# A change to a kernel

A Trainium2 kernel in raw Bass. Each change is traced through the code before it is run; then its result is given, and at the end why.

## The inputs

From the reference program:

~~~python
kernel_name = 'mk_decoder_preln_d1_seqx_r4_5ef8a4'
~~~

The reference program's inputs, by name, type and shape:

~~~text
x: float32 [16, 256, 512]
ctx_2048: float32 [16, 256, 512]
L0_attn_wq: float32 [512, 512]
L0_attn_wk: float32 [32, 512]
L0_attn_wv: float32 [32, 512]
L0_attn_wo: float32 [512, 512]
L0_attn_k_compress_w: float32 [8, 32]
L0_attn_v_compress_w: float32 [8, 32]
L0_attn_k_decompress_w: float32 [32, 8]
L0_attn_v_decompress_w: float32 [32, 8]
L0_xattn_w: float32 [512]
L0_xattn_u: float32 [512]
L0_ffn_w_gate: float32 [2048, 512]
L0_ffn_w_up: float32 [2048, 512]
L0_ffn_w_down: float32 [512, 2048]
L0_ffn_ln_weight: float32 [2048]
~~~

## The kernel

This version passes the check below. Parts that the changes do not touch are left out, as marked.

~~~python
import numpy as np
import concourse.bass as bass
from concourse import mybir
from concourse.alu_op_type import AluOpType as ALU
fp32 = mybir.dt.float32
bf16 = mybir.dt.bfloat16
ACT = mybir.ActivationFunctionType
AX = mybir.AxisListType
B, S, D = 16, 256, 512
H, HD, MLA = 16, 32, 8
I = 2048
P = 128
NT = S // P
NC = D // P
NI = I // P
BLK = 64
QW = 3 * BLK
QE = HD + 1
QP = 3 * QE
SUM = HD + 1
ROUNDS = 2 * NC
FN = 512
NF = I // FN
MAGIC = 12582912.0
LN_EPS, RMS_EPS, QUANT_EPS, SUM_EPS = 1e-5, 1e-6, 1e-5, 1e-8
U_BOUND = 80.0
class Event:
    def __init__(self, nc, name, per=1, unit=1):
        self.sem, self.per, self.unit = nc.alloc_semaphore(name), per, unit
    def at(self, b, k=None):
        return self.unit * (self.per * b + (self.per if k is None else k + 1))
def build(nc, a, out, scratch, kv_scratch):
    def sb(name, shape, dt=fp32):
        return nc.alloc_sbuf_tensor(name, shape, dt)
    ident = sb("ident", [P, P])
    ident_bf = sb("ident_bf", [P, P], bf16)
    cos_q = sb("cos_q", [P, NT, HD])
# ... lines 38 to 45 stand in the diff
    wq_sb = sb("wq_sb", [P, NC, D])
    wo_sb = sb("wo_sb", [P, NC, D])
    wkv_sb = sb("wkv_sb", [P, NC, 3 * HD])
    squeeze = sb("squeeze", [3 * HD, 2 * MLA])
    grow_k = sb("grow_k", [2 * MLA, P])
    grow_v = sb("grow_v", [2 * MLA, HD])
    w_up_gate = sb("w_up_gate", [P, 2, NC, I], bf16)
    w_down = sb("w_down", [P, NI, D], bf16)
    lnw = sb("lnw", [P, I])
# ... lines 55 to 58 left out
    abs_sums = sb("abs_sums", [P, 3, NC])
    abs_sum = sb("abs_sum", [P, 3])
    abs_tot = sb("abs_tot", [P, 3])
    w_mean = sb("w_mean", [P, 3])
    w_scale = sb("w_scale", [P, 3])
    ext = sb("ext", [P, 4, B])
# ... lines 65 to 78 left out
    prob = sb("prob", [P, 2, NT, 2, QW])
    rec = sb("rec", [P, NT * H * 2])
    tok = sb("tok", [P, NT, D])
    att_all = sb("att_all", [P, NT * H * 2 * SUM])
    att = att_all[:, :].rearrange("p (n e) -> p n e", e=SUM)
    att_heads = att.rearrange("p (t h s) e -> p t h (s e)", t=NT, h=H)
    q_rope, q_sin = [att_all[:, k * NT * H * QE:(k + 1) * NT * H * QE].rearrange("p (t h e) -> p t h e", t=NT, e=QE)
                     for k in (0, 1)]
# ... lines 87 to 131 stand in the diff
        return bank[k][:, :].rearrange("p (c s) -> p c s", c=c)
    sc = {n: wkv_s[:, k, :] for k, n in enumerate(("grow", "neg_grow", "decay", "u", "h", "neg_h"))}
    both = (0, 1)
# ... lines 135 to 158 stand in the diff
    kv_grid, v_set = event("kv_grid", 5), event("v_set", 3)
    roped, parts_cut = event("roped", 4 * NT), event("parts_cut", 6 * NT)
    scored, prob_set = event("scored", 2 * ROUNDS), event("prob_set", 2 * ROUNDS)
    summed, att_out = event("summed", ROUNDS), event("att_out", 2 * ROUNDS)
    blended, heads_made, heads_out, wo_made = [
        event(n, k) for n, k in (("blended", 5), ("heads_made", NT), ("heads_out", NT), ("wo_made", NT))]
    x1_set, x1_bn, x1_mv, x1_var, x1_rstd, x1_norm = [
        event(n, k) for n, k in (("x1_set", NT), ("x1_bn", NT), ("x1_mv", NT), ("x1_var", 1), ("x1_rstd", 1),
                                 ("x1_norm", NT))]
# ... lines 168 to 172 left out
        event(n, k) for n, k in (("y_T", NT), ("x2_set", NT), ("x2_bn", NT), ("x2_mv", NT), ("x2_var", 1),
                                 ("x2_rstd", 1))]
    f_norm, f_peak, f_deq, f_scale, f_square, f_scaled, f_quant = [
        event(n, k) for n, k in (("f_norm", NT), ("f_peak", 3), ("f_deq", 2), ("f_scale", 1), ("f_square", 2),
                                 ("f_scaled", NT), ("f_quant", NT))]
# ... lines 178 to 180 left out
    sq_sum, ms_set, h_norm, h_peak, h_scale, h_quant = [
        event(n, k * NT) for n, k in (("sq_sum", 1), ("ms_set", 3), ("h_norm", 1), ("h_peak", 1), ("h_scale", 4),
                                      ("h_quant", 2))]
    hid_made, hid_out, down_made, out_set = [
        event(n, k * NT) for n, k in (("hid_made", 2), ("hid_out", 2), ("down_made", 1), ("out_set", 1))]
    def sq_before(t, n):
# ... lines 187 to 212 stand in the diff
            sy.dma_start(xT, scratch[b]).then_inc(xT_loaded.sem, 16)
            if b:
                sy.wait_ge(summed.sem, summed.at(b - 1))
            sy.dma_start(kv_b[:, :], kv_scratch[b]).then_inc(kv_loaded.sem, 16)
            if b:
                sy.wait_ge(ctx_T.sem, ctx_T.at(b - 1))
            sy.dma_start(ctx_b[:, :, :], a["ctx"][b].rearrange("(t p) d -> p t d", p=P)).then_inc(ctx_loaded.sem, 16)
        def load_residual(b):
            if b:
                sy.wait_ge(x2_set.sem, x2_set.at(b - 1))
            sy.dma_start(x1[:, :, :], a["x"][b].rearrange("(t p) d -> p t d", p=P)).then_inc(res_loaded.sem, 16)
        def hand_over(f):
            if f:
                for t in range(NT):
                    sy.wait_ge(out_stored[t].sem, out_stored[t].at(f - 1))
            sy.wait_ge(x2_set.sem, x2_set.at(f))
            sy.dma_start(x2[:, :, :], x2_new[:, :, :]).then_inc(x2_handed.sem, 16)
# ... lines 230 to 239 stand in the diff
                att_loads(b)
            if f >= 0:
                hand_over(f)
# ... lines 243 to 248 stand in the diff
            sy.wait_ge(out_stored[t].sem, out_stored[t].at(B - 1))
    def tensor_program(te):
        def transposed(src, k0, done):
            for c in range(NC):
                for t in range(NT):
# ... lines 254 to 295 stand in the diff
                if b:
                    te.wait_ge(exp_set.sem, exp_set.at(b - 1))
            for c in range(NC):
                last = te.matmul(bank[2 + t][:, :], xT[:, c, t * P:(t + 1) * P], wq_sb[:, c, :],
                                 start=c == 0, stop=c == NC - 1)
            last.then_inc(q_made.sem, 1)
# ... lines 302 to 406 left out
        def hidden_T(f, t):
# ... lines 408 to 412 left out
            for k in range(2):
                b = (4 if t == 0 else 0) + k
                for c in range(NI // 2):
                    src = hid_q[:, t, (k * NI // 2 + c) * P:(k * NI // 2 + c + 1) * P]
                    last = te.transpose(bank_bf[b][:, c * P:(c + 1) * P], src, ident_bf[:, :])
                last.then_inc(hid_made.sem, 1)
        def down(f, t):
            if t and f + 1 < B:
                te.wait_ge(x2_set.sem, x2_set.at(f + 1, 0))
            for c in range(NI):
                if c % (NI // 2) == 0:
                    te.wait_ge(hid_out.sem, hid_out.at(f, 2 * t + c // (NI // 2)))
                last = te.matmul(bank[(4, 6)[t]][:, :], hid_T[:, t, c, :], w_down[:, c, :],
# ... lines 426 to 438 stand in the diff
                queries(b, 0)
            if do_ffn:
                gate_up(f, 0, 3)
            if do_att:
# ... lines 443 to 484 left out
            if do_att:
                heads(b)
                attention_out(b)
            if do_wkv:
# ... lines 489 to 494 stand in the diff
            if do_att:
                wkv_keys(b)
    def scalar_program(se):
        for dst, src in ((ident, "ident"), (rope_kv, "rope_kv"), (squeeze, "squeeze"), (grow_k, "grow_k"),
# ... lines 499 to 532 stand in the diff
            se.activation(sc["decay"], sc["decay"], ACT.Exp).then_inc(wkv_tabs.sem, 1)
            for c in range(NC):
                se.activation(decay_tab[:, c, :], steps_t[:, 0, :], ACT.Exp, scale=sc["neg_grow"][:, c:c + 1],
                              bias=sc["neg_h"][:, c:c + 1]).then_inc(wkv_tabs.sem, 1)
# ... lines 537 to 552 stand in the diff
                se.wait_ge(table_set.sem, 3 * i + k)
            se.activation(warm[:, :], ln_eps[:, 0:1], function).then_inc(table_set.sem, 1)
        def set_values(b):
# ... lines 556 to 558 left out
            for part, lo, hi in ((0, 0, BLK), (1, 0, P), (2, BLK, P)):
                se.activation(v_win[lo:hi, :, part, 0:HD], v_q[lo:hi, :, :], ACT.Identity,
                              scale=grid[lo:hi, 0, 1:2], bias=grid[lo:hi, 2, 1:2]).then_inc(v_set.sem, 1)
# ... lines 562 to 597 left out
        def silu(f, t, n):
# ... lines 599 to 603 left out
            se.activation(gated[:, n % 2, :], bank[4 + 2 * (NF * t + n) % 3][:, :], ACT.Silu,
                          scale=deq[:, 0, t:t + 1]).then_inc(silu_set.sem, 1)
        def squares(f, t, n):
            se.wait_ge(hid_set.sem, hid_set.at(f, NF * t + n))
            se.activation(gated[:, n % 2, :], hid[:, n % 2, :], ACT.Square,
                          accum_out=fs[:, t, n:n + 1]).then_inc(sq_set.sem, 1)
        def keep_hidden(f, t):
            for k in range(2):
                if f:
                    se.wait_ge(down_made.sem, down_made.at(f - 1, t))
                se.wait_ge(hid_made.sem, hid_made.at(f, 2 * t + k))
# ... lines 615 to 622 stand in the diff
            do_att, do_wkv, do_ffn = b < B, 0 <= w < B, f >= 0
# ... lines 624 to 630 stand in the diff
                silu(f, 0, 3)
# ... lines 632 to 650 left out
            if do_att:
# ... lines 652 to 659 stand in the diff
                for r in range(2, ROUNDS):
# ... lines 661 to 666 stand in the diff
                keep_heads(b)
            if do_wkv:
                keep_tokens(w)
            if do_att:
# ... lines 671 to 678 left out
            if 0 <= ahead < B:
                squares(ahead, 0, 1)
    def vector_program(ve):
        ve.memset(minus_half[:, :], -0.5).then_inc(eps_set.sem, 1)
        ve.memset(rms_eps[:, :], RMS_EPS).then_inc(eps_set.sem, 1)
# ... lines 684 to 737 stand in the diff
            ve.tensor_scalar(sc["grow"], w_, 0.0, None, ALU.max).then_inc(wkv_const.sem, 1)
            ve.wait_ge(wkv_const.sem, wkv_const.at(0, 0))
            ve.tensor_scalar(sc["neg_grow"], sc["grow"], -1.0, None, ALU.mult).then_inc(wkv_const.sem, 1)
# ... lines 741 to 743 left out
            ve.tensor_scalar(sc["h"], sc["u"], 0.5, None, ALU.mult).then_inc(wkv_const.sem, 1)
            ve.tensor_scalar(sc["neg_h"], sc["u"], -0.5, None, ALU.mult).then_inc(wkv_const.sem, 1)
            ve.memset(v_win[:, :, :, :], 0.0).then_inc(win_set.sem, 1)
            ve.wait_ge(win_set.sem, win_set.at(0, 0))
# ... lines 748 to 764 stand in the diff
                grid_set.sem, 1)
            ve.wait_ge(grid_set.sem, grid_set.at(0, 0))
            ve.tensor_scalar(grid[:, 0, :], grid[:, 0, :], 1.0 / 255.0, None, ALU.mult).then_inc(grid_set.sem, 1)
            ve.tensor_scalar(grid[:, 2, :], both_ext[:, 1, :], -1.0, None, ALU.mult).then_inc(grid_set.sem, 1)
            ve.wait_ge(grid_set.sem, grid_set.at(0, 2))
            ve.reciprocal(grid[:, 1, :], grid[:, 0, :]).then_inc(grid_set.sem, 1)
            ve.tensor_scalar(k_scale[:, :], grid[:, 0, 0:1], float(1.0 / np.sqrt(HD)), None, ALU.mult).then_inc(
                grid_set.sem, 1)
            ve.wait_ge(grid_set.sem, grid_set.at(0, 4))
# ... lines 774 to 790 stand in the diff
            ve.wait_ge(bn.sem, bn.at(b))
            ve.memset(spare[:, :], 0.0)
            for t in range(NT):
                ve.bn_aggr(mv[:, t, :], st[:, t, :]).then_inc(mv_done.sem, 1)
        def normalise(name, src, dst, done):
            st, mv, rs = stats[name]
# ... lines 797 to 867 left out
                ve.bn_stats(stats["att"][0][:, t, :], x1[:, t, :]).then_inc(x1_bn.sem, 1)
# ... lines 869 to 903 left out
                ve.bn_stats(stats["wkv"][0][:, t, :], x2_new[:, t, :]).then_inc(x2_bn.sem, 1)
# ... lines 905 to 966 left out
        def hidden_quantise(f, t):
# ... lines 968 to 973 left out
            ve.tensor_scalar(hid_q[:, t, :], hid_w[:, t, :], MAGIC, MAGIC, ALU.add, ALU.subtract).then_inc(
                h_quant.sem, 1)
        def output(f, t):
            ve.wait_ge(down_made.sem, down_made.at(f, t))
# ... lines 978 to 986 stand in the diff
            if do_att:
# ... lines 988 to 999 left out
            if do_ffn:
                hidden(f, 1, 0)
# ... lines 1002 to 1007 stand in the diff
# ... lines 1008 to 1013 left out
            if do_wkv:
# ... lines 1015 to 1020 stand in the diff
# ... lines 1021 to 1038 left out
            if 0 <= ahead < B:
                hidden(ahead, 0, 0)
                hidden(ahead, 0, 1)
    def pool_program(ge):
# ... lines 1043 to 1073 stand in the diff
        def weights(w, k):
            dst, src, by = ((G, E, decay_tab), (Gv, Ev, decay_tab), (E, E, bonus_tab), (Ev, Ev, bonus_tab))[k]
# ... lines 1076 to 1080 left out
            ge.tensor_tensor(dst[:, :, :], src[:, :, :], by[:, :, :], op=ALU.mult).then_inc(weighed.sem, 1)
# ... lines 1082 to 1095 left out
            ge.tensor_tensor(c["rstd"], c["ms"], minus_half[:, 0:1], op=ALU.pow).then_inc(ms_set.sem, 1)
# ... lines 1097 to 1100 left out
        def add_states(w):
            ge.wait_ge(weighed.sem, weighed.at(w, 3))
            for k in (0, 1):
                cs = slice(2 * k, 2 * k + 2)
                ge.wait_ge(state_set.sem, state_set.at(w, NC))
                ge.tensor_tensor(E[:, cs, :], E[:, cs, :], den_state[:, cs, 0:S], op=ALU.add).then_inc(den_set.sem, 1)
            ge.wait_ge(state_set.sem, state_set.at(w))
            ge.tensor_tensor(Ev[:, :, :], Ev[:, :, :], num_state[:, :, 0:S], op=ALU.add).then_inc(num_set.sem, 1)
        def outputs(w, k):
            cs = slice(2 * k, 2 * k + 2)
            ge.wait_ge(inv_set.sem, inv_set.at(w, k))
# ... lines 1112 to 1122 stand in the diff
                weights(w, 0)
# ... lines 1124 to 1145 left out
            if do_wkv:
# ... lines 1147 to 1152 stand in the diff
    sync_program(nc.sync)
# ... lines 1154 to 1184 left out
    squeeze = np.zeros((3 * HD, 2 * MLA), np.float32)
# ... lines 1186 to 1188 left out
    grow_k = np.zeros((2 * MLA, P), np.float32)
    grow_v = np.zeros((2 * MLA, HD), np.float32)
# ... lines 1191 to 1208 left out
    scratch = nc.dram_tensor("x_norm_T", (B, P, NC, S), fp32).ap()
    kv_scratch = nc.dram_tensor("k_v_raw", (B, P, S + NT * HD), fp32).ap()
# ... lines 1211 to 1213 left out
~~~

## The check

Each version is built for the chip and then run in the instruction-level simulator with its race detector on. The run must end, and the outputs must be finite and agree with the reference within bounds. A version can fail by a data race, a semaphore race, a deadlock, NaN or inf, wrong values, a read of memory that it has not written, or a refusal by the build. The simulator fills memory that was never written with NaN and refuses most reads of bytes that still belong to an earlier tile.

## Change 1, to the kernel above

~~~diff
--- before.py
+++ after.py
@@ -38,8 +38,8 @@
     sin_q = sb("sin_q", [P, NT, HD])
     rope_kv = sb("rope_kv", [3 * HD, S])
     blend = sb("blend", [P, NT * H * 2])
-    minus_half = sb("minus_half", [P, 2])
-    ln_eps = sb("ln_eps", [P, 2])
+    minus_half = sb("minus_half", [P, 2 * NT])
+    ln_eps = sb("ln_eps", [P, 2 * NT])
     rms_eps = sb("rms_eps", [P, 1])
     spare = sb("spare", [P, 1])
     warm = sb("warm", [P, 1])
@@ -87,45 +87,51 @@
     q_parts = [flat[:, 0:H * QP // 2].bitcast(bf16).rearrange("p (h n e) -> p h n e", h=H, n=3)
                for flat in (tok[:, :, :].rearrange("p t d -> p (t d)"),
                             prob[:, :, :, :, :].rearrange("p a b c q -> p (a b c q)"))]
-    x1 = sb("x1", [P, NT, D])
+    x12 = sb("x12", [P, 2, NT, D])
+    x1, x2 = x12[:, 0], x12[:, 1]
+    xw = sb("xw", [P, 2, NT, D])
+    tok_f, x2_new = xw[:, 0], xw[:, 1]
     sums = sb("sums", [P, 4 * NC * S + 2 * NC * (S + 1)])
     E, Ev, G, Gv = [sums[:, k * NC * S:(k + 1) * NC * S].rearrange("p (c s) -> p c s", c=NC) for k in range(4)]
     num_state, den_state = [
         sums[:, 4 * NC * S + k * NC * (S + 1):4 * NC * S + (k + 1) * NC * (S + 1)]
         .rearrange("p (c s) -> p c s", c=NC) for k in (0, 1)]
-    tok_f = sb("tok_f", [P, NT, D])
     amax = sb("amax", [P, 2, NT])
     q_tok = sb("q_tok", [P, NT, D], bf16)
-    x2_new = sb("x2_new", [P, NT, D])
-    x2 = sb("x2", [P, NT, D])
     qT = sb("qT", [P, NC, S], bf16)
     deq = sb("deq", [P, 2, NT])
     up_square = sb("up_square", [P, NT])
-    gated = sb("gated", [P, 2, FN])
-    hid = sb("hid", [P, 2, FN])
-    hid_w = sb("hid_w", [P, NT, I])
-    hid_q = sb("hid_q", [P, NT, I], bf16)
-    hid_T = sb("hid_T", [P, NT, NI, P], bf16)
+    junk = sb("junk", [P, 4 * FN])
+    gated = junk[:, 0:2 * FN].rearrange("p (n f) -> p n f", n=2)
+    hid = junk[:, 2 * FN:].rearrange("p (n f) -> p n f", n=2)
+    work = sb("work", [P, NC * I])
+    hid_w = work[:, 0:NT * I].rearrange("p (t n) -> p t n", t=NT)
+    hid_q = work[:, NT * I:NT * I + NT * I // 2].bitcast(bf16).rearrange("p (t n) -> p t n", t=NT)
+    hid_T = work[:, NT * I + NT * I // 2:].bitcast(bf16).rearrange("p (t c s) -> p t c s", t=NT, c=NI)
     fs = sb("fs", [P, NT, NF + 8])
     col_names = ("am", "ms", "rstd", "norm", "top", "inv", "qscale", "deq")
     col = [{n: fs[:, t, NF + k:NF + k + 1] for k, n in enumerate(col_names)} for t in range(NT)]
-    def placed(where, at, n):
-        return where[:, at:at + n]
-    steps_t = x2_new[:, 0, :].rearrange("p (n s) -> p n s", n=2)
-    x_in = [placed(sums, u * NT * D, NT * D).rearrange("p (t d) -> p t d", t=NT) for u in (0, 1)]
-    xn_in = [placed(sums, (2 + u) * NT * D, NT * D).rearrange("p (t d) -> p t d", t=NT) for u in (0, 1)]
-    xT_in = [placed(sums, (4 + u) * NC * S, NC * S).rearrange("p (c s) -> p c s", c=NC) for u in (0, 1)]
-    roped_kv = [placed(att_all, u * S, S)[0:3 * HD, :] for u in (0, 1)]
-    small_kv = [placed(att_all, (2 + u) * S, S)[0:2 * MLA, :] for u in (0, 1)]
-    kv_raw = [placed(att_all, 4 * S + u * (S + NT * HD), S + NT * HD) for u in (0, 1)]
-    stage = [hid_w[:, 0, :], hid_w[:, 1, :], hid_T[:, :, :, :].rearrange("p t c s -> p (t c s)").bitcast(fp32)]
-    stage_as_loaded = [stage[0], stage[1], stage[2].rearrange("p (c n) -> p c n", n=D)]
+    steps_t = tok[:, 0, :].rearrange("p (n s) -> p n s", n=2)
+    x_in = [x12, xw]
+    xn_in = sums[:, 0:2 * NT * D].rearrange("p (u t d) -> p u t d", u=2, t=NT)
+    xT_in = [sums[:, (1 + k) * 2 * NC * S:(2 + k) * 2 * NC * S].rearrange("p (u c s) -> p u c s", u=2, c=NC)
+             for k in (0, 1)]
+    roped_kv = att_all[0:3 * HD, 0:2 * S].rearrange("p (u s) -> p u s", u=2)
+    small_kv = att_all[0:2 * MLA, 2 * S:4 * S].rearrange("p (u s) -> p u s", u=2)
+    RAW = S + NT * HD
+    kv_raw = [prob[:, :, :, :, :].rearrange("p a b c q -> p (a b c q)")[:, k * 2 * RAW:(k + 1) * 2 * RAW]
+              .rearrange("p (u n) -> p u n", u=2) for k in (0, 1)]
+    w_in = [work[:, :], work[:, :],
+            w_up_gate[:, :, :, :].rearrange("p m c n -> p (m c n)").bitcast(fp32)]
     mats = [a["wgT"].rearrange("(c p) n -> c p n", p=P), a["wuT"].rearrange("(c p) n -> c p n", p=P),
             a["wdT"].rearrange("(k c p) n -> k p c n", p=P, c=NI // NC)]
     tern_dst = [w_up_gate[:, 0, :, :], w_up_gate[:, 1, :, :],
                 w_down[:, :, :].rearrange("p (k c) n -> p k (c n)", k=NC)]
-    stats = {n: (sb(f"stats_{n}", [P, NT, 6]), sb(f"mv_{n}", [P, NT, 2]), sb(f"rstd_{n}", [P, NT]))
-             for n in ("u0", "u1", "att", "wkv")}
+    GATE, UP, DOWN = 0, 1, 2
+    def w_chunk(m, k):
+        return w_in[m][:, k * I:(k + 1) * I]
+    stats = {n: (sb(f"stats_{n}", [P, k, 6]), sb(f"mv_{n}", [P, k, 2]), sb(f"rstd_{n}", [P, k]))
+             for n, k in (("x", 2 * NT), ("att", NT), ("wkv", NT))}
     bank = [nc.alloc_psum_tensor(f"bank{k}", [P, 512], fp32) for k in range(8)]
     bank_bf = [bank[k][:, :].bitcast(bf16) for k in range(8)]
     def in_bank(k, c):
@@ -135,24 +141,27 @@
     PAIRS = B // 2
     def event(name, per=1, unit=1):
         return Event(nc, name, per, unit)
-    first_loads, const_loads = event("first_loads", 6, 16), event("const_loads", 10, 16)
-    x_loaded = [event(f"x_loaded{u}", unit=16) for u in both]
-    xT_stored = [event(f"xT_stored{u}", unit=16) for u in both]
-    kv_stored = [event(f"kv_stored{u}", unit=16) for u in both]
-    w_loaded = [event(f"w_loaded{m}", unit=16) for m in range(3)]
+    first_loads, large_loads = event("first_loads", 6, 16), event("large_loads", 3, 16)
+    const_loads = event("const_loads", 7, 16)
+    x_loaded = [event(f"x_loaded{k}", unit=16) for k in both]
+    xT_stored = [event(f"xT_stored{k}", unit=16) for k in both]
+    kv_stored = [event(f"kv_stored{k}", unit=16) for k in both]
+    w_loaded = [[event(f"w_loaded{m}{k}", unit=16) for k in range(NC)] for m in range(3)]
     xT_loaded, kv_loaded, ctx_loaded, res_loaded = [
         event(n, unit=16) for n in ("xT_loaded", "kv_loaded", "ctx_loaded", "res_loaded")]
     x2_handed = event("x2_handed", unit=16)
     out_stored = [event(f"out_stored{t}", unit=16) for t in range(NT)]
     eps_set, ext_set, win_set = event("eps_set", 3), event("ext_set"), event("win_set", 4)
-    key_bn, key_mv, key_norm = event("key_bn", 2), event("key_mv", 2), event("key_norm", 2)
+    key_bn, key_mv, key_norm = event("key_bn", 2 * NT), event("key_mv", 2 * NT), event("key_norm", 2 * NT)
     key_var, key_rstd = event("key_var"), event("key_rstd")
-    key_xT, key_xT_out = event("key_xT", 2), event("key_xT_out", 2)
+    key_xT, key_xT_out = event("key_xT", 4), event("key_xT_out", 4)
     key_kv, key_roped, key_small, key_small_out = [
         event(n) for n in ("key_kv", "key_roped", "key_small", "key_small_out")]
-    key_grown, key_raw = event("key_grown", 2), event("key_raw", 6)
-    w_summed, w_scaled, w_round, w_tern = [event(n, 3) for n in ("w_summed", "w_scaled", "w_round", "w_tern")]
-    w_col, w_all, w_mean_set, w_scale_set = [event(n) for n in ("w_col", "w_all", "w_mean_set", "w_scale_set")]
+    key_grown, key_raw, key_ext = event("key_grown", 2), event("key_raw", 2), event("key_ext", 4)
+    w_summed, w_scaled, w_round, w_tern = [
+        [event(f"{n}{m}", NC) for m in range(3)] for n in ("w_summed", "w_scaled", "w_round", "w_tern")]
+    w_col, w_all, w_mean_set, w_scale_set = [
+        [event(f"{n}{m}") for m in range(3)] for n in ("w_col", "w_all", "w_mean_set", "w_scale_set")]
     wkv_const, wkv_tabs = event("wkv_const", 6), event("wkv_tabs", 1 + 2 * NC)
     ext_col, ext_everywhere, grid_set = event("ext_col"), event("ext_everywhere"), event("grid_set", 6)
     q_made, q_cut, q_stacked = event("q_made", NT), event("q_cut", 2 * NT), event("q_stacked", 2 * NT)
@@ -187,26 +196,22 @@
         return (0, NF * t + n - 2) if n >= 2 else (1 - t, NF * (1 - t) + n + 2)
     def sync_program(sy):
         def load_x(j):
-            for u in both:
-                if j:
-                    sy.wait_ge(key_norm.sem, key_norm.at(2 * (j - 1) + u))
-                sy.dma_start(x_in[u], a["x"][j * 2 + u].rearrange("(t p) d -> p t d", p=P)).then_inc(
-                    x_loaded[u].sem, 16)
-        def load_weights(n):
-            second, k = divmod(n, NC)
-            for m in range(3):
-                if second and not k and not m:
-                    sy.wait_ge(w_summed.sem, w_summed.at(NC - 1))
-                elif second and k:
-                    sy.wait_ge(w_tern.sem, w_tern.at(k - 1, m))
-                elif not second and k:
-                    sy.wait_ge(w_summed.sem, w_summed.at(k - 1, m))
-                sy.dma_start(stage_as_loaded[m], mats[m][k]).then_inc(w_loaded[m].sem, 16)
-        load_x(0)
+            if j >= 2:
+                sy.wait_ge(key_norm.sem, key_norm.at(j - 2))
+            sy.dma_start(x_in[j % 2][:, :, :, :], a["x"][2 * j:2 * j + 2].rearrange("u (t p) d -> p u t d", p=P)
+                         ).then_inc(x_loaded[j % 2].sem, 16)
+        def load_weights(m, k):
+            dst = w_chunk(m, k)
+            sy.dma_start(dst.rearrange("p (c n) -> p c n", n=D) if m == DOWN else dst, mats[m][k]).then_inc(
+                w_loaded[m][k].sem, 16)
         for j in range(PAIRS):
-            if j + 1 < PAIRS:
-                load_x(j + 1)
-            load_weights(j)
+            load_x(j)
+            if 2 <= j < 2 + NC:
+                load_weights(DOWN, j - 2)
+            elif j >= 2 + NC:
+                load_weights(GATE, j - 2 - NC)
+        load_weights(GATE, 2)
+        load_weights(GATE, 3)
         def att_loads(b):
             if b:
                 sy.wait_ge(q_made.sem, q_made.at(b - 1))
@@ -230,10 +235,10 @@
         def store(f, t):
             sy.wait_ge(out_set.sem, out_set.at(f, t))
             sy.dma_start(out[f].rearrange("(t p) d -> t p d", p=P)[t], x2[:, t, :]).then_inc(out_stored[t].sem, 16)
-        for u in both:
-            sy.wait_ge(xT_stored[u].sem, xT_stored[u].at(PAIRS - 1))
-            sy.wait_ge(kv_stored[u].sem, kv_stored[u].at(PAIRS - 1))
-        sy.wait_ge(key_raw.sem, key_raw.at(B - 1))
+        for k in both:
+            sy.wait_ge(xT_stored[k].sem, xT_stored[k].at(PAIRS // 2 - 1))
+            sy.wait_ge(kv_stored[k].sem, kv_stored[k].at(PAIRS // 2 - 1))
+        sy.wait_ge(key_norm.sem, key_norm.at(PAIRS - 1))
         for i in range(B + 2):
             b, f = i, i - 2
             if b < B:
@@ -243,6 +248,10 @@
                 store(f, 0)
             if b < B:
                 load_residual(b)
+            if i == 0:
+                for k in range(NC):
+                    sy.wait_ge(w_tern[GATE].sem, w_tern[GATE].at(0, k))
+                    load_weights(UP, k)
             if f >= 0:
                 store(f, 1)
         for t in range(NT):
@@ -254,42 +263,54 @@
                     last = te.transpose(in_bank(k0 + c // 2, 2)[:, c % 2, t * P:(t + 1) * P],
                                         src[:, t, c * P:(c + 1) * P], ident[:, :])
             last.then_inc(done.sem, 1)
-        def keys(j):
+        def keys_T(j):
+            te.wait_ge(key_norm.sem, key_norm.at(j))
             for u in both:
-                b = 2 * j + u
-                te.wait_ge(key_norm.sem, key_norm.at(b))
-                if j:
-                    te.wait_ge(key_xT_out.sem, key_xT_out.at(b - 2))
-                for c in range(NC):
-                    for t in range(NT):
-                        last = te.transpose(in_bank(4 * u + c // 2, 2)[:, c % 2, t * P:(t + 1) * P],
-                                            xn_in[u][:, t, c * P:(c + 1) * P], ident[:, :])
-                    if c % 2:
-                        last.then_inc(key_xT.sem, 1)
+                for n in (0, 1):
+                    if j:
+                        te.wait_ge(key_xT_out.sem, key_xT_out.at(j - 1, 2 * u + n))
+                    for c in (2 * n, 2 * n + 1):
+                        for t in range(NT):
+                            last = te.transpose(in_bank(2 * u + n, 2)[:, c % 2, t * P:(t + 1) * P],
+                                                xn_in[:, u, t, c * P:(c + 1) * P], ident[:, :])
+                    last.then_inc(key_xT.sem, 1)
+        def keys_squeeze(j):
+            te.wait_ge(key_roped.sem, key_roped.at(j))
+            if j:
+                te.wait_ge(key_small_out.sem, key_small_out.at(j - 1))
+            te.matmul(bank[5][0:2 * MLA, :], squeeze[:, :], roped_kv.rearrange("p u s -> p (u s)"), start=True,
+                      stop=True).then_inc(key_small.sem, 1)
+        def keys_project(j):
+            te.wait_ge(key_xT_out.sem, key_xT_out.at(j))
+            if j:
+                te.wait_ge(key_roped.sem, key_roped.at(j - 1))
+            for c in range(NC):
+                last = te.matmul(in_bank(4, 2)[0:3 * HD], wkv_sb[:, c, :], xT_in[j % 2][:, :, c, :],
+                                 start=c == 0, stop=c == NC - 1)
+            last.then_inc(key_kv.sem, 1)
+        def keys_grow(j):
+            te.wait_ge(key_small_out.sem, key_small_out.at(j))
+            if j:
+                te.wait_ge(key_raw.sem, key_raw.at(j - 1))
+                te.wait_ge(key_ext.sem, key_ext.at(j - 1))
+            te.matmul(bank[6][:, :], grow_k[:, :], small_kv.rearrange("p u s -> p (u s)"), start=True,
+                      stop=True).then_inc(key_grown.sem, 1)
             for u in both:
-                b = 2 * j + u
-                te.wait_ge(key_xT_out.sem, key_xT_out.at(b))
-                if j:
-                    te.wait_ge(key_raw.sem, key_raw.at(b - 2))
-                for c in range(NC):
-                    last = te.matmul(bank[4 * u + 2][0:3 * HD, 0:S], wkv_sb[:, c, :], xT_in[u][:, c, :],
-                                     start=c == 0, stop=c == NC - 1)
-                last.then_inc(key_kv.sem, 1)
-            for u in both:
-                te.wait_ge(key_roped.sem, key_roped.at(2 * j + u))
-                te.matmul(bank[4 * u + 3][0:2 * MLA, 0:S], squeeze[:, :], roped_kv[u], start=True,
-                          stop=True).then_inc(key_small.sem, 1)
-            for u in both:
-                te.wait_ge(key_small_out.sem, key_small_out.at(2 * j + u))
-                te.matmul(bank[4 * u + 2][:, 0:S], grow_k[:, :], small_kv[u], start=True, stop=True).then_inc(
-                    key_grown.sem, 1)
                 for t in range(NT):
-                    last = te.matmul(bank[4 * u + 3][:, t * HD:(t + 1) * HD], small_kv[u][:, t * P:(t + 1) * P],
-                                     grow_v[:, :], start=t == 0, stop=True, skip_group_check=True)
-                last.then_inc(key_grown.sem, 1)
+                    n = u * NT + t
+                    last = te.matmul(bank[7][:, n * HD:(n + 1) * HD], small_kv[:, u, t * P:(t + 1) * P],
+                                     grow_v[:, :], start=n == 0, stop=True, skip_group_check=True)
+            last.then_inc(key_grown.sem, 1)
         te.wait_ge(first_loads.sem, first_loads.at(0))
-        for j in range(PAIRS):
-            keys(j)
+        for j in range(PAIRS + 1):
+            if j < PAIRS:
+                keys_T(j)
+            if j:
+                keys_squeeze(j - 1)
+            if j < PAIRS:
+                keys_project(j)
+            if j:
+                keys_grow(j - 1)
         def queries(b, t):
             if t == 0:
                 te.wait_ge(xT_loaded.sem, xT_loaded.at(b))
@@ -426,13 +447,12 @@
                                  start=c == 0, stop=c == NI - 1)
             last.then_inc(down_made.sem, 1)
         te.wait_ge(const_loads.sem, const_loads.at(0))
-        te.wait_ge(key_raw.sem, key_raw.at(B - 1))
-        te.wait_ge(key_xT_out.sem, key_xT_out.at(B - 1))
+        te.wait_ge(large_loads.sem, large_loads.at(0))
+        te.wait_ge(key_raw.sem, key_raw.at(PAIRS - 1))
+        te.wait_ge(key_ext.sem, key_ext.at(PAIRS - 1))
         for i in range(B + 2):
             b, w, f, ahead = i, i - 1, i - 2, i - 1
             do_att, do_wkv, do_ffn = b < B, 0 <= w < B, f >= 0
-            if i == 1:
-                te.wait_ge(w_tern.sem, w_tern.at(NC - 1))
             if do_ffn:
                 gate_up(f, 0, 2)
             if do_att:
@@ -489,6 +509,8 @@
                 tokens_T(w)
             if do_att:
                 context(b)
+            if ahead == 0:
+                te.wait_ge(w_tern[UP].sem, w_tern[UP].at(0))
             if 0 <= ahead < B:
                 gate_up(ahead, 0, 0)
                 gate_up(ahead, 0, 1)
@@ -499,34 +521,44 @@
                          (grow_v, "grow_v")):
             se.dma_start(dst.ap(), a[src]).then_inc(first_loads.sem, 16)
         se.dma_start(wkv_sb[:, :, :], a["wkvT"].rearrange("(c p) n -> p c n", p=P)).then_inc(first_loads.sem, 16)
-        def keys(j):
+        def keep_xT(j):
+            if j >= 2:
+                se.wait_ge(xT_stored[j % 2].sem, xT_stored[j % 2].at(j // 2 - 1))
+                se.wait_ge(key_kv.sem, key_kv.at(j - 2))
             for u in both:
-                b = 2 * j + u
-                if j:
-                    se.wait_ge(xT_stored[u].sem, xT_stored[u].at(j - 1))
-                    se.wait_ge(key_kv.sem, key_kv.at(b - 2))
                 for n in (0, 1):
-                    se.wait_ge(key_xT.sem, key_xT.at(b, n))
-                    se.copy(xT_in[u][:, 2 * n:2 * n + 2, :], in_bank(4 * u + n, 2)).then_inc(key_xT_out.sem, 1)
-            for u in both:
-                se.wait_ge(key_xT_out.sem, key_xT_out.at(2 * j + u))
-                se.dma_start(scratch[j * 2 + u], xT_in[u]).then_inc(xT_stored[u].sem, 16)
-            for u in both:
-                se.wait_ge(key_small.sem, key_small.at(2 * j + u))
-                se.copy(small_kv[u], bank[4 * u + 3][0:2 * MLA, 0:S]).then_inc(key_small_out.sem, 1)
-        def sum_weights(k):
-            for m in range(3):
-                se.wait_ge(w_loaded[m].sem, w_loaded[m].at(k))
-                se.activation(stage[m], stage[m], ACT.Abs, accum_out=abs_sums[:, m, bass.ds(k, 1)]).then_inc(
-                    w_summed.sem, 1)
-        def scale_weights(k):
-            for m in range(3):
-                se.wait_ge(w_loaded[m].sem, w_loaded[m].at(NC + k))
-                se.activation(stage[m], stage[m], ACT.Copy, scale=w_scale[:, m:m + 1]).then_inc(w_scaled.sem, 1)
-        def store_keys(j):
-            for u in both:
-                se.wait_ge(key_raw.sem, key_raw.at(2 * j + u))
-                se.dma_start(kv_scratch[j * 2 + u], kv_raw[u]).then_inc(kv_stored[u].sem, 16)
+                    se.wait_ge(key_xT.sem, key_xT.at(j, 2 * u + n))
+                    se.copy(xT_in[j % 2][:, u, 2 * n:2 * n + 2, :], in_bank(2 * u + n, 2)).then_inc(
+                        key_xT_out.sem, 1)
+            se.wait_ge(key_xT_out.sem, key_xT_out.at(j))
+            se.dma_start(scratch[2 * j:2 * j + 2].rearrange("u p c s -> p u c s"), xT_in[j % 2]).then_inc(
+                xT_stored[j % 2].sem, 16)
+        def keep_small(j):
+            se.wait_ge(key_small.sem, key_small.at(j))
+            if j:
+                se.wait_ge(key_grown.sem, key_grown.at(j - 1))
+            se.copy(small_kv.rearrange("p u s -> p (u s)"), bank[5][0:2 * MLA, :]).then_inc(key_small_out.sem, 1)
+        def keep_raw(j):
+            if j >= 2:
+                se.wait_ge(kv_stored[j % 2].sem, kv_stored[j % 2].at(j // 2 - 1))
+            se.wait_ge(key_grown.sem, key_grown.at(j, 0))
+            se.copy(kv_raw[j % 2][:, :, 0:S], in_bank(6, 2)).then_inc(key_raw.sem, 1)
+            se.wait_ge(key_grown.sem, key_grown.at(j, 1))
+            se.copy(kv_raw[j % 2][:, :, S:], bank[7][:, 0:2 * NT * HD].rearrange("p (u n) -> p u n", u=2)).then_inc(
+                key_raw.sem, 1)
+            se.wait_ge(key_raw.sem, key_raw.at(j))
+            se.dma_start(kv_scratch[2 * j:2 * j + 2].rearrange("u p n -> p u n"), kv_raw[j % 2]).then_inc(
+                kv_stored[j % 2].sem, 16)
+        def sum_weights(m, k):
+            se.wait_ge(w_loaded[m][k].sem, w_loaded[m][k].at(0))
+            se.activation(junk[:, :], w_chunk(m, k), ACT.Abs, accum_out=abs_sums[:, m, k:k + 1]).then_inc(
+                w_summed[m].sem, 1)
+        def scale_weights(m, k):
+            if k == 0:
+                se.wait_ge(w_scale_set[m].sem, w_scale_set[m].at(0))
+            se.wait_ge(w_summed[m].sem, w_summed[m].at(0, k))
+            se.activation(w_chunk(m, k), w_chunk(m, k), ACT.Copy, scale=w_scale[:, m:m + 1]).then_inc(
+                w_scaled[m].sem, 1)
         def wkv_tables():
             se.wait_ge(const_loads.sem, const_loads.at(0))
             se.wait_ge(wkv_const.sem, wkv_const.at(0))
@@ -537,16 +569,17 @@
                 se.activation(bonus_tab[:, c, :], steps_t[:, 1, :], ACT.Exp, scale=sc["neg_grow"][:, c:c + 1],
                               bias=sc["h"][:, c:c + 1]).then_inc(wkv_tabs.sem, 1)
         se.wait_ge(first_loads.sem, first_loads.at(0))
-        for j in range(PAIRS):
-            keys(j)
-            if j < NC:
-                sum_weights(j)
-            else:
-                if j == NC:
-                    se.wait_ge(w_scale_set.sem, w_scale_set.at(0))
-                scale_weights(j - NC)
-            store_keys(j)
-            if j == NC - 1:
+        for j in range(PAIRS + 1):
+            if j < PAIRS:
+                keep_xT(j)
+            if j:
+                keep_small(j - 1)
+                keep_raw(j - 1)
+            if 3 <= j < 3 + NC:
+                sum_weights(DOWN, j - 3)
+            elif j >= 3 + NC:
+                sum_weights(GATE, j - 3 - NC)
+            if j == 3:
                 wkv_tables()
         def table(i, k, function):
             if 3 * i + k:
@@ -615,8 +648,11 @@
                 se.copy(hid_T[:, t, k * NI // 2:(k + 1) * NI // 2, :],
                         bank_bf[(4 if t == 0 else 0) + k].rearrange("p (c s) -> p c s", c=NI // 2)).then_inc(
                     hid_out.sem, 1)
-        for u in both:
-            se.wait_ge(kv_stored[u].sem, kv_stored[u].at(PAIRS - 1))
+        sum_weights(GATE, 2)
+        sum_weights(GATE, 3)
+        for k in both:
+            se.wait_ge(xT_stored[k].sem, xT_stored[k].at(PAIRS // 2 - 1))
+            se.wait_ge(kv_stored[k].sem, kv_stored[k].at(PAIRS // 2 - 1))
         se.wait_ge(grid_set.sem, grid_set.at(0))
         for i in range(B + 2):
             b, w, f, ahead = i, i - 1, i - 2, i - 1
@@ -624,7 +660,8 @@
             if do_att:
                 set_values(b)
             if i == 1:
-                se.wait_ge(w_tern.sem, w_tern.at(NC - 1))
+                for k in range(NC):
+                    sum_weights(UP, k)
             if do_ffn:
                 silu(f, 0, 2)
                 squares(f, 0, 2)
@@ -652,8 +689,13 @@
                 keep_sums(b, 0)
                 probs(b, 1)
                 probs(b, 2)
+            if i == 0:
+                scale_weights(DOWN, 0)
+            if do_att:
                 keep_sums(b, 1)
                 probs(b, 3)
+            if i == 0:
+                scale_weights(DOWN, 1)
             if do_ffn:
                 keep_hidden(f, 0)
             if do_att:
@@ -661,6 +703,10 @@
                     keep_sums(b, r)
                     if r + 2 < ROUNDS:
                         probs(b, r + 2)
+                    if i == 0:
+                        scale_weights(DOWN if r < 4 else GATE, r % 4)
+                    elif i == 1 and r < 6:
+                        scale_weights(UP, r - 2)
             if do_ffn:
                 keep_hidden(f, 1)
             if do_att:
@@ -684,54 +730,54 @@
         ve.memset(ln_eps[:, :], LN_EPS).then_inc(eps_set.sem, 1)
         ve.memset(ext[:, :, :], -3.0e38).then_inc(ext_set.sem, 1)
         ve.wait_ge(first_loads.sem, first_loads.at(0))
+        def keys_stats(j):
+            st, mv, rs = stats["x"]
+            ve.wait_ge(x_loaded[j % 2].sem, x_loaded[j % 2].at(j // 2))
+            for u in both:
+                for t in range(NT):
+                    ve.bn_stats(st[:, NT * u + t, :], x_in[j % 2][:, u, t, :]).then_inc(key_bn.sem, 1)
+            ve.wait_ge(key_bn.sem, key_bn.at(j))
+            if j:
+                ve.wait_ge(key_rstd.sem, key_rstd.at(j - 1))
+            ve.memset(spare[:, :], 0.0)
+            for n in range(2 * NT):
+                ve.bn_aggr(mv[:, n, :], st[:, n, :]).then_inc(key_mv.sem, 1)
         def keys_norm(j):
+            st, mv, rs = stats["x"]
+            ve.wait_ge(key_rstd.sem, key_rstd.at(j))
+            if j:
+                ve.wait_ge(key_xT.sem, key_xT.at(j - 1))
             for u in both:
-                b = 2 * j + u
-                st, mv, rs = stats[f"u{u}"]
-                ve.wait_ge(x_loaded[u].sem, x_loaded[u].at(j))
-                if j:
-                    ve.wait_ge(key_rstd.sem, key_rstd.at(b - 2))
                 for t in range(NT):
-                    ve.bn_stats(st[:, t, :], x_in[u][:, t, :]).then_inc(key_bn.sem, 1)
-                ve.wait_ge(key_bn.sem, key_bn.at(b))
-                ve.memset(spare[:, :], 0.0)
-                for t in range(NT):
-                    ve.bn_aggr(mv[:, t, :], st[:, t, :]).then_inc(key_mv.sem, 1)
-            for u in both:
-                b = 2 * j + u
-                st, mv, rs = stats[f"u{u}"]
-                ve.wait_ge(key_rstd.sem, key_rstd.at(b))
-                if j:
-                    ve.wait_ge(key_xT.sem, key_xT.at(b - 2))
-                for t in range(NT):
-                    ve.tensor_scalar(xn_in[u][:, t, :], x_in[u][:, t, :], mv[:, t, 0:1], rs[:, t:t + 1],
+                    n = NT * u + t
+                    ve.tensor_scalar(xn_in[:, u, t, :], x_in[j % 2][:, u, t, :], mv[:, n, 0:1], rs[:, n:n + 1],
                                      ALU.subtract, ALU.mult).then_inc(key_norm.sem, 1)
         def keys_rope(j):
-            for u in both:
-                ve.wait_ge(key_kv.sem, key_kv.at(2 * j + u))
-                ve.tensor_tensor(roped_kv[u], bank[4 * u + 2][0:3 * HD, 0:S], rope_kv[:, :], op=ALU.mult).then_inc(
-                    key_roped.sem, 1)
-        def keys_raw(j):
-            for u in both:
-                b = 2 * j + u
-                if j:
-                    ve.wait_ge(kv_stored[u].sem, kv_stored[u].at(j - 1))
-                else:
-                    ve.wait_ge(ext_set.sem, ext_set.at(0))
-                for n, (src, dst, rows) in enumerate(((bank[4 * u + 2][:, 0:S], kv_raw[u][:, 0:S], HD),
-                                                      (bank[4 * u + 3][:, 0:NT * HD], kv_raw[u][:, S:], P))):
-                    ve.wait_ge(key_grown.sem, key_grown.at(b, n))
-                    ve.tensor_copy(dst, src).then_inc(key_raw.sem, 1)
-                    ve.tensor_reduce(ext[0:rows, 2 * n, bass.ds(b, 1)], src[0:rows], AX.X, ALU.max).then_inc(
-                        key_raw.sem, 1)
-                    ve.tensor_reduce(ext[0:rows, 2 * n + 1, bass.ds(b, 1)], src[0:rows], AX.X, ALU.min,
-                                     negate=True).then_inc(key_raw.sem, 1)
-        def round_weights(k):
-            for m in range(3):
-                ve.wait_ge(w_scaled.sem, w_scaled.at(k, m))
-                ve.tensor_scalar(stage[m], stage[m], MAGIC, MAGIC, ALU.add, ALU.subtract).then_inc(w_round.sem, 1)
-                ve.wait_ge(w_round.sem, w_round.at(k, m))
-                ve.tensor_scalar(tern_dst[m][:, k, :], stage[m], 1.0, -1.0, ALU.min, ALU.max).then_inc(w_tern.sem, 1)
+            ve.wait_ge(key_kv.sem, key_kv.at(j))
+            if j:
+                ve.wait_ge(key_small.sem, key_small.at(j - 1))
+            ve.tensor_tensor(roped_kv, in_bank(4, 2)[0:3 * HD],
+                             rope_kv[:, :].unsqueeze(1).to_broadcast([3 * HD, 2, S]), op=ALU.mult).then_inc(
+                key_roped.sem, 1)
+        def keys_ext(j):
+            if j == 0:
+                ve.wait_ge(ext_set.sem, ext_set.at(0))
+            for n, (src, rows) in enumerate(((in_bank(6, 2), HD),
+                                             (bank[7][:, 0:2 * NT * HD].rearrange("p (u n) -> p u n", u=2), P))):
+                ve.wait_ge(key_grown.sem, key_grown.at(j, n))
+                ve.tensor_reduce(ext[0:rows, 2 * n, 2 * j:2 * j + 2], src[0:rows], AX.X, ALU.max).then_inc(
+                    key_ext.sem, 1)
+                ve.tensor_reduce(ext[0:rows, 2 * n + 1, 2 * j:2 * j + 2], src[0:rows], AX.X, ALU.min,
+                                 negate=True).then_inc(key_ext.sem, 1)
+        def round_weights(m, k):
+            ve.wait_ge(w_scaled[m].sem, w_scaled[m].at(0, k))
+            ve.tensor_scalar(w_chunk(m, k), w_chunk(m, k), MAGIC, MAGIC, ALU.add, ALU.subtract).then_inc(
+                w_round[m].sem, 1)
+            if m == GATE and k == 0:
+                ve.wait_ge(w_tern[DOWN].sem, w_tern[DOWN].at(0))
+            ve.wait_ge(w_round[m].sem, w_round[m].at(0, k))
+            ve.tensor_scalar(tern_dst[m][:, k, :], w_chunk(m, k), 1.0, -1.0, ALU.min, ALU.max).then_inc(
+                w_tern[m].sem, 1)
         def wkv_constants():
             w_, u_ = wu[:, 0, :], wu[:, 1, :]
             ve.wait_ge(const_loads.sem, const_loads.at(0))
@@ -748,17 +794,17 @@
             ve.memset(v_win[0:BLK, :, 0, HD:SUM], 1.0).then_inc(win_set.sem, 1)
             ve.memset(v_win[:, :, 1, HD:SUM], 1.0).then_inc(win_set.sem, 1)
             ve.memset(v_win[BLK:P, :, 2, HD:SUM], 1.0).then_inc(win_set.sem, 1)
-        def weight_means():
-            ve.wait_ge(w_summed.sem, w_summed.at(NC - 1))
-            ve.tensor_reduce(abs_sum[:, :], abs_sums[:, :, :], AX.X, ALU.add).then_inc(w_col.sem, 1)
-            ve.wait_ge(w_all.sem, w_all.at(0))
-            ve.tensor_scalar(w_mean[:, :], abs_tot[:, :], 1.0 / (I * D), QUANT_EPS, ALU.mult, ALU.max).then_inc(
-                w_mean_set.sem, 1)
-            ve.wait_ge(w_mean_set.sem, w_mean_set.at(0))
-            ve.reciprocal(w_scale[:, :], w_mean[:, :]).then_inc(w_scale_set.sem, 1)
+        def weight_mean(m):
+            ve.wait_ge(w_summed[m].sem, w_summed[m].at(0))
+            ve.tensor_reduce(abs_sum[:, m:m + 1], abs_sums[:, m, :], AX.X, ALU.add).then_inc(w_col[m].sem, 1)
+            ve.wait_ge(w_all[m].sem, w_all[m].at(0))
+            ve.tensor_scalar(w_mean[:, m:m + 1], abs_tot[:, m:m + 1], 1.0 / (I * D), QUANT_EPS, ALU.mult,
+                             ALU.max).then_inc(w_mean_set[m].sem, 1)
+            ve.wait_ge(w_mean_set[m].sem, w_mean_set[m].at(0))
+            ve.reciprocal(w_scale[:, m:m + 1], w_mean[:, m:m + 1]).then_inc(w_scale_set[m].sem, 1)
         def set_grid():
             both_ext = ext_all[:, :].rearrange("p (n m) -> p m n", m=2)
-            ve.wait_ge(key_raw.sem, key_raw.at(B - 1))
+            ve.wait_ge(key_ext.sem, key_ext.at(PAIRS - 1))
             ve.tensor_reduce(ext1[:, :], ext[:, :, :], AX.X, ALU.max).then_inc(ext_col.sem, 1)
             ve.wait_ge(ext_everywhere.sem, ext_everywhere.at(0))
             ve.tensor_tensor(grid[:, 0, :], both_ext[:, 0, :], both_ext[:, 1, :], op=ALU.add).then_inc(
@@ -774,17 +820,19 @@
             ve.tensor_scalar(k_shift[:, :], grid[:, 2, 0:1], grid[:, 1, 0:1], 128.0, ALU.mult, ALU.add).then_inc(
                 grid_set.sem, 1)
             ve.wait_ge(grid_set.sem, grid_set.at(0, 5))
+        keys_stats(0)
         keys_norm(0)
-        for j in range(PAIRS):
-            keys_rope(j)
+        for j in range(PAIRS + 1):
+            if j + 1 < PAIRS:
+                keys_stats(j + 1)
+            if j < PAIRS:
+                keys_rope(j)
             if j + 1 < PAIRS:
                 keys_norm(j + 1)
-            keys_raw(j)
-            if j >= NC:
-                round_weights(j - NC)
-            if j == NC - 1:
+            if j:
+                keys_ext(j - 1)
+            if j == 2:
                 wkv_constants()
-                weight_means()
         set_grid()
         def row_stats(name, b, bn, mv_done):
             st, mv, rs = stats[name]
@@ -978,9 +1026,9 @@
             ve.wait_ge(x2_handed.sem, x2_handed.at(f))
             ve.scalar_tensor_tensor(x2[:, t, :], bank[(4, 6)[t]][:, :], col[t]["deq"], x2[:, t, :],
                                     op0=ALU.mult, op1=ALU.add).then_inc(out_set.sem, 1)
-        for u in both:
-            ve.wait_ge(kv_stored[u].sem, kv_stored[u].at(PAIRS - 1))
-            ve.wait_ge(xT_stored[u].sem, xT_stored[u].at(PAIRS - 1))
+        for k in both:
+            ve.wait_ge(kv_stored[k].sem, kv_stored[k].at(PAIRS // 2 - 1))
+            ve.wait_ge(xT_stored[k].sem, xT_stored[k].at(PAIRS // 2 - 1))
         for i in range(B + 2):
             b, w, f, ahead = i, i - 1, i - 2, i - 1
             do_att, do_wkv, do_ffn = b < B, 0 <= w < B, f >= 0
@@ -1002,6 +1050,14 @@
                 hidden(f, 1, 1)
             if do_att:
                 cut(b, 1)
+            if i == 0:
+                weight_mean(DOWN)
+                weight_mean(GATE)
+                for m in (DOWN, GATE):
+                    for k in range(NC):
+                        round_weights(m, k)
+            elif i == 1:
+                weight_mean(UP)
             if do_ffn:
                 hidden(f, 1, 2)
                 peak(f, 0)
@@ -1015,6 +1071,9 @@
                 scan(w, 1)
                 divide(w, 0)
                 divide(w, 1)
+            if i == 1:
+                for k in range(NC):
+                    round_weights(UP, k)
             if do_ffn:
                 peak(f, 1)
             if do_wkv:
@@ -1043,31 +1102,28 @@
         for dst, src in ((ident_bf, "ident_bf"), (cos_q, "cos_q"), (sin_q, "sin_q"), (blend, "blend"),
                          (wu, "wu"), (k_row, "k_row")):
             ge.dma_start(dst.ap(), a[src]).then_inc(const_loads.sem, 16)
-        for dst, src in ((wq_sb, "wqT"), (wo_sb, "woT")):
-            ge.dma_start(dst[:, :, :], a[src].rearrange("(c p) n -> p c n", p=P)).then_inc(const_loads.sem, 16)
         ge.dma_start(steps_t, a["steps_t"]).then_inc(const_loads.sem, 16)
-        ge.dma_start(lnw[:, :], a["lnw"].to_broadcast([P, I])).then_inc(const_loads.sem, 16)
         ge.wait_ge(eps_set.sem, eps_set.at(0))
         def row_rstd(name, b, mv_done, var, rstd):
             st, mv, rs = stats[name]
             ge.wait_ge(mv_done.sem, mv_done.at(b))
-            ge.tensor_tensor(rs[:, :], mv[:, :, 1], ln_eps[:, :], op=ALU.add).then_inc(var.sem, 1)
+            n = mv.shape[1]
+            ge.tensor_tensor(rs[:, :], mv[:, :, 1], ln_eps[:, 0:n], op=ALU.add).then_inc(var.sem, 1)
             ge.wait_ge(var.sem, var.at(b))
-            ge.tensor_tensor(rs[:, :], rs[:, :], minus_half[:, :], op=ALU.pow).then_inc(rstd.sem, 1)
-        def keys_rstd(j):
-            for u in both:
-                b = 2 * j + u
-                if j:
-                    ge.wait_ge(key_norm.sem, key_norm.at(b - 2))
-                row_rstd(f"u{u}", b, key_mv, key_var, key_rstd)
-        keys_rstd(0)
+            ge.tensor_tensor(rs[:, :], rs[:, :], minus_half[:, 0:n], op=ALU.pow).then_inc(rstd.sem, 1)
+        def weight_total(m):
+            ge.wait_ge(w_col[m].sem, w_col[m].at(0))
+            ge.partition_all_reduce(abs_tot[:, m:m + 1], abs_sum[:, m:m + 1], P, bass.bass_isa.ReduceOp.add).then_inc(
+                w_all[m].sem, 1)
         for j in range(PAIRS):
-            if j + 1 < PAIRS:
-                keys_rstd(j + 1)
-            if j == NC - 1:
-                ge.wait_ge(w_col.sem, w_col.at(0))
-                ge.partition_all_reduce(abs_tot[:, :], abs_sum[:, :], P, bass.bass_isa.ReduceOp.add).then_inc(
-                    w_all.sem, 1)
+            if j:
+                ge.wait_ge(key_norm.sem, key_norm.at(j - 1))
+            row_rstd("x", j, key_mv, key_var, key_rstd)
+            if j == 1:
+                for dst, src in ((wq_sb, "wqT"), (wo_sb, "woT")):
+                    ge.dma_start(dst[:, :, :], a[src].rearrange("(c p) n -> p c n", p=P)).then_inc(
+                        large_loads.sem, 16)
+                ge.dma_start(lnw[:, :], a["lnw"].to_broadcast([P, I])).then_inc(large_loads.sem, 16)
         ge.wait_ge(ext_col.sem, ext_col.at(0))
         ge.partition_all_reduce(ext_all[:, :], ext1[:, :], P, bass.bass_isa.ReduceOp.max).then_inc(
             ext_everywhere.sem, 1)
@@ -1112,11 +1168,15 @@
             ge.wait_ge(num_set.sem, num_set.at(w))
             ge.tensor_tensor(Ev[:, cs, :], Ev[:, cs, :], E[:, cs, :], op=ALU.mult).then_inc(y_set.sem, 1)
         ge.wait_ge(wkv_tabs.sem, wkv_tabs.at(0))
+        ge.wait_ge(large_loads.sem, large_loads.at(0))
         for i in range(B + 2):
             b, w, f, ahead = i, i - 1, i - 2, i - 1
             do_att, do_wkv, do_ffn = b < B, 0 <= w < B, f >= 0
-            if i == 1:
-                ge.wait_ge(w_tern.sem, w_tern.at(NC - 1))
+            if i == 0:
+                weight_total(DOWN)
+                weight_total(GATE)
+            elif i == 1:
+                weight_total(UP)
             if do_ffn:
                 weigh_hidden(f, 0, 2)
             if do_wkv:
@@ -1147,6 +1207,8 @@
                 row_rstd("wkv", w, x2_mv, x2_var, x2_rstd)
             if do_att:
                 row_rstd("att", b, x1_mv, x1_var, x1_rstd)
+            if ahead == 0:
+                ge.wait_ge(w_tern[UP].sem, w_tern[UP].at(0))
             if 0 <= ahead < B:
                 weigh_hidden(ahead, 0, 0)
                 weigh_hidden(ahead, 0, 1)
~~~

### Trace

1. The diff, hunk by hunk.
   - `minus_half` and `ln_eps` widen to 2·NT = 4 columns.
   - x1/x2 become halves of `x12`, and tok_f/x2_new halves of `xw`. `gated` and `hid` become halves of `junk`. hid_w, hid_q and hid_T become slices of `work`. `steps_t` moves to `tok`, `kv_raw` to `prob`. DOWN stages in `w_up_gate`, GATE and UP in `work`.
   - Weight events become per matrix; key events become per pair.
   - Sync: pair loads, then DOWN and GATE loads, then UP loads at i=0.
   - Tensor: a pipelined key phase on banks 0-3, 4, 5, 6 and 7.
   - Scalar: `keep_raw` replaces the vector copy; `sum_weights` writes `junk`; scaling moves into i=0 and i=1.
   - Vector: `keys_ext`, `weight_mean` and `round_weights` are split and moved.
   - Pool: `large_loads` and `weight_total`.

2. Shapes.
   - `work` is 8192 floats: hid_w 0-4095, hid_q 4096-6143, hid_T 6144-8191, which is 4096 bf16 = 2·16·128.
   - `w_up_gate` holds 16384 bf16 = 8192 fp32, or four DOWN chunks of 2048.
   - `kv_raw` ends at 2·640 = 1280 of `prob`'s 1536 floats.
   - `xT_in` ends at 6144 of `sums`' 6152. `small_kv` ends at 1024 of `att_all`'s 2112.
   - The merged buffers replace equal sizes, so space does not grow noticeably.

3. Counts.
   - const_loads: six small loads and steps_t make 7; `large_loads` has 3.
   - key_norm, key_bn and key_mv rise 4 per pair, as does key_xT.
   - key_raw rises 2, key_ext 4 and key_grown 2 per pair. These match their events.

4. Does the key pipeline hang?
   - At j=0 tensor does keys_T(0) and project(0). Vector does rope(0), then norm(1).
   - At j=1 tensor does keys_T(1), squeeze(0), project(1), grow(0), and scalar does keep_xT(1), keep_small(0), keep_raw(0).
   - rope(1) needs key_small(0), which comes before project(1) on tensor. Pool's row_rstd(1) needs key_norm(0), which is set.
   - At the last trip, j=8, squeeze(7) and grow(7) need rope(7) and small_out(7); both exist. No cycle.

5. Old bytes under new names.
   - `load_residual(0)` overwrites x12 after `sy.wait_ge(key_norm.sem, key_norm.at(PAIRS - 1))`.
   - `prob` is rewritten after kv_stored, waited for by scalar and vector at value 64.
   - GATE's ternary output overwrites DOWN's staging only after `ve.wait_ge(w_tern[DOWN].sem, w_tern[DOWN].at(0))`.
   - UP chunk k lands in `work` after w_tern[GATE] k.
   - Pool's hid_w writes wait for w_tern[UP]. Each reuse is ordered.

6. Does vector's bn_aggr for pair j+1 overwrite `mv` under norm(j)? `ve.wait_ge(key_bn.sem, key_bn.at(j))` waits on bn_stats issued after that norm on the same FIFO engine, so the norm has ended.

7. Weights in the main loop.
   - At i=0 scalar scales DOWN 0 and 1, DOWN 2 and 3 at r=2,3, and GATE 0-3 at r=4..7. Vector rounds in that order.
   - At i=1 UP scales at r=2..5.
   - Pool's `weight_total(DOWN)` sits at the head of i=0 and waits for vector after `cut(b, 1)`. Whether that cut needs later pool work is in left-out lines, so nothing is concluded from it.

8. `sum_weights` formerly wrote in place; now every call writes the whole `junk[:, :]`.
   - Is each write ordered after the one before? For DOWN 0-3 and GATE 0, the next trip holds `se.wait_ge(key_xT_out.sem, key_xT_out.at(j))`, or a key_raw wait, on increments of later scalar instructions. That closes them.
   - After the loop come `sum_weights(GATE, 2)` and `sum_weights(GATE, 3)`, directly behind GATE 1. Their only waits are on w_loaded[0][1..3], DMA semaphores whose loads wait for no sum. No w_summed wait stands between.
   - Two 2048-column writes to the same bytes are therefore issued back to back with no semaphore between them. `for k in range(NC): sum_weights(UP, k)` at i=1 repeats it four times.

9. Is ScalarE queue order enough for that? The Trainium skill's PSUM page calls the ScalarE queue strict FIFO, which is issue order. Its VectorE page measures same-engine overlap hazards where no semaphore stands between instructions, though for read-after-write. The kernel itself waits for overwrites on one engine: `se.wait_ge(table_set.sem, 3 * i + k)` before rewriting `warm`, and `ve.wait_ge(win_set.sem, win_set.at(0, 0))` before the second memset of `v_win`. Those waits have little purpose unless such overwrites count as unordered. The values are discarded, so numbers do not suffer; the race detector is the risk.

10. Banks 6 and 7. Formerly vector alone read the grown keys.
   - Now scalar's `se.copy(kv_raw[j % 2][:, :, 0:S], in_bank(6, 2))` and vector's `tensor_reduce` over `in_bank(6, 2)` both wait for key_grown.at(j, 0), value 1 at j=0, and nothing else orders them.
   - The same holds for bank 7 at value 2. Rows 0-31 of bank 6 and all rows of bank 7 are shared.
   - The Trainium skill's PSUM page says a ScalarE read and a VectorE read of one bank and quadrant at once raise a collision, disjoint columns included. The next tensor write waits for both key_raw and key_ext, so only the read pair is exposed.
   - Whether the simulator counts a read pair is not shown, but the pair is unordered on every trip.

11. Operands. The projection output is 512 fp32 columns, one bank. The DMAs keep the partition in dim 0. tensor_reduce over [rows, 2, 256] gives two columns, matching `2 * j:2 * j + 2`. Nothing is refused on the printed lines.

12. Weighing. Two places lack an order: the simultaneous scalar and vector reads of banks 6 and 7 on every trip, and the repeated `junk` writes, from GATE 1 to GATE 3 and from UP 0 to UP 3. Both would be reported as a data race; the bank reads come first if read pairs count, otherwise the `junk` writes. No deadlock or wrong value follows from the printed lines. The forecast is a data race, with doubt about how strictly the detector treats one engine's overwrites and two readers of a bank.

Verdict before the run: it fails with a data race (chance of passing: 38 in 100).

### Result

The version failed with a data race.

~~~text
PsumBankConflict: PSUM bank conflict (core 0): Activation READ(bank6) and the earlier DVE READ(bank6) both use PSUM bank 6, partitions 0-31, and nothing orders them: the earlier instruction is DVE instruction #47 and engine Activation is only synchronized with DVE instructions through #31.
Prior Instruction I-9701 : DVE TensorReduce out=[dt.float32@ext_set+16:[[64, 32], [1, 2]]] in=[dt.float32@bank6_set:[[512, 32], [256, 2], [1, 256]]] op=AluOpType.min axis=AxisListType.X negate=True  update:S[key_ext]++1
Current Instruction I-6845 : ACT TensorCopy wait:S[key_grown]>=1 out=[dt.float32@prob_set:[[1536, 128], [320, 2], [1, 256]]] in=[dt.float32@bank6_set:[[512, 128], [1, 512]]]  update:S[key_raw]++1
~~~

## Trying a fix

Step 10 found it: ACT's I-6845 copies bank 6 on `key_grown>=1` while DVE #47, I-9701, reduces it, ACT being synchronized only through #31. The reductions must follow `key_raw`, bank by bank, which no copy opposes. Step 8's unordered `junk` writes are chained too.

~~~diff
--- before.py
+++ after.py
@@ -552,4 +552,9 @@
         def sum_weights(m, k):
             se.wait_ge(w_loaded[m][k].sem, w_loaded[m][k].at(0))
+            if k:
+                se.wait_ge(w_summed[m].sem, w_summed[m].at(0, k - 1))
+            elif m != DOWN:
+                before = DOWN if m == GATE else GATE
+                se.wait_ge(w_summed[before].sem, w_summed[before].at(0))
             se.activation(junk[:, :], w_chunk(m, k), ACT.Abs, accum_out=abs_sums[:, m, k:k + 1]).then_inc(
                 w_summed[m].sem, 1)
@@ -766,4 +771,5 @@
                                              (bank[7][:, 0:2 * NT * HD].rearrange("p (u n) -> p u n", u=2), P))):
                 ve.wait_ge(key_grown.sem, key_grown.at(j, n))
+                ve.wait_ge(key_raw.sem, key_raw.at(j, n))
                 ve.tensor_reduce(ext[0:rows, 2 * n, 2 * j:2 * j + 2], src[0:rows], AX.X, ALU.max).then_inc(
                     key_ext.sem, 1)
~~~

Each reduction now follows the scalar copy of its bank, and the next `keys_grow` still waits for both readers. No copy waits for the reduction of its own pair, so no cycle arises. The `w_summed` waits count only earlier sums on the same engine. The main risk is the main loop, which the first fault hid: `weight_total(DOWN)` before vector's `cut(b, 1)` could deadlock, and reused bytes could race. Chance of passing: 66 in 100.

The patched version passed the check.

The run confirms the ordered bank reads and the main loop that the forecast doubted; the patched version was not run on a chip. It cures the fault: `keys_ext` reads each bank after its copy. The overlap of copy and reductions on one bank is given up, and the `key_grown` wait there is now redundant. `keep_raw` could wait for `key_ext` instead. No run tested the `w_summed` hunk alone, so its need is not proven.

## Why change 1 failed

The rule is that two engines' accesses to one PSUM bank and 32-partition quadrant must be ordered, reads included. It comes from the message and the Trainium skill's PSUM page, where overlapping ScalarE and VectorE reads raised `PSUM_COLLISION` and colliding readers mostly got wrong data, so the order matters on a chip too. Before the change VectorE did both the copy and the reductions. This kernel on a chip: not run.

The trace in hindsight. Step 10 decided it. The result settles its open doubt: the checker counts an unordered read pair.

Step 8's "repeats it four times" is false: four UP calls form three back-to-back pairs.

Step 7 stopped at left-out lines. Step 5's "Each reuse is ordered" rests partly on left-out lines. Step 9's inference from `warm` and `v_win` was a guess about the detector.

The second fault named, consecutive `junk` writes, was not reported in the failing run, and no run had the bank reads ordered with those writes unordered, so whether the check reports it is open. The patched version does not have it: `sum_weights` now waits on `w_summed` of the previous chunk.

To carry over. When work on a PSUM bank is split from one engine to two, check that the two engines' accesses to each bank and quadrant are ordered, even when both only read; a common wait on the producer does not order them.
